# A change to a kernel

A Trainium2 kernel in raw Bass. Each change is traced through the code before it is run; then its result is given, and at the end why.

## The inputs

From the reference program:

~~~python
kernel_name = 'mk_gnn_preln_d1_gnn_r8_646952'
_drawn_inputs = setup_inputs
def setup_inputs(seed: int=0):
    np.random.seed(seed)
    _w = jnp.asarray
    def _rec_inputs():
        import jax
        import jax.numpy as jnp
        _gk = jax.random.key(seed)
        x = -0.000202 + 1 * jax.random.normal(jax.random.fold_in(_gk, 1), (12500, 64), jnp.float32)
        src = jax.random.randint(jax.random.fold_in(_gk, 2), (200000,), 0, 12500, jnp.int32)
        dst = jax.random.randint(jax.random.fold_in(_gk, 3), (200000,), 0, 12500, jnp.int32)
        _o = jnp.argsort(dst, stable=True)
        src = src[_o]
        dst = dst[_o]
        edge_attr_64 = -8.16379e-05 + 0.999858 * jax.random.normal(jax.random.fold_in(_gk, 12), (200000, 64), jnp.float32)
        return (x, src, dst, edge_attr_64)
    x, src, dst, edge_attr_64 = _rec_inputs()
    def _L0_gnn_setup():
        import jax, jax.numpy as jnp
        import numpy as np
        N_NODES = 12500
        N_EDGES = 200000
        IN_SIZE = 64
        OUT_SIZE = 64
        N_HEADS = 2
        NEG_SLOPE = 0.2
        BN_EPS = 1e-05
        key = jax.random.key(seed)
        ks = jax.random.split(key, 8)
        atom = jax.random.normal(ks[0], (N_NODES, IN_SIZE), dtype=jnp.float32)
        bond = jax.random.normal(ks[1], (N_EDGES, IN_SIZE), dtype=jnp.float32)
        W = jax.random.normal(ks[2], (IN_SIZE, OUT_SIZE * N_HEADS), dtype=jnp.float32) * 0.1
        attn_l = jax.random.normal(ks[3], (N_HEADS, OUT_SIZE), dtype=jnp.float32) * 0.1
        attn_r = jax.random.normal(ks[4], (N_HEADS, OUT_SIZE), dtype=jnp.float32) * 0.1
        bn_gamma = jnp.ones((OUT_SIZE,), dtype=jnp.float32)
        bn_beta = jnp.zeros((OUT_SIZE,), dtype=jnp.float32)
        src = jax.random.randint(ks[5], (N_EDGES,), 0, N_NODES, dtype=jnp.int32)
        dst = jax.random.randint(ks[6], (N_EDGES,), 0, N_NODES, dtype=jnp.int32)
        return {'atom': atom, 'bond': bond, 'W': W, 'attn_l': attn_l, 'attn_r': attn_r, 'bn_gamma': bn_gamma, 'bn_beta': bn_beta, 'src': src, 'dst': dst}
    _L0_gnn_all = _L0_gnn_setup()
    _L0_gnn_in = {k: v for k, v in _L0_gnn_all.items() if k in ('W', 'attn_l', 'attn_r', 'bn_gamma', 'bn_beta')}
    del _L0_gnn_all
    return {'x': x, 'src': src, 'dst': dst, 'edge_attr_64': edge_attr_64, 'L0_gnn_W': _L0_gnn_in['W'], 'L0_gnn_attn_l': _L0_gnn_in['attn_l'], 'L0_gnn_attn_r': _L0_gnn_in['attn_r'], 'L0_gnn_bn_gamma': _L0_gnn_in['bn_gamma'], 'L0_gnn_bn_beta': _L0_gnn_in['bn_beta']}
def setup_inputs(seed=0):
    import zlib
    import numpy as np
    out = dict(_drawn_inputs(seed))
    spreads = {'L0_gnn_bn_gamma': (1.0, 0.2), 'L0_gnn_bn_beta': (0.0, 0.1)}
    factors = {}
    for name, (base, spread) in spreads.items():
        noise = np.random.default_rng([zlib.crc32(name.encode()), seed]).standard_normal(out[name].shape)
        drawn = base * np.exp(spread * noise) if base else spread * noise
        out[name] = jnp.asarray(drawn.astype(out[name].dtype))
    for name, factor in factors.items():
        out[name] = (out[name] * factor).astype(out[name].dtype)
    return out
~~~

## The kernel

This version passes the check below. Parts that the changes do not touch are left out, as marked.

~~~python
import concourse.bass as bass
from concourse import mybir
from contextlib import ExitStack
N, E, F, H = 12500, 200000, 64, 2
P = 128
EPP = 2
GROUP = P * EPP
WIN = 32
CG = 16
CT = CG * EPP
NQ = 4
GQ, TQ = CG // NQ, CT // NQ
RAW = 2
CHUNK = CG * GROUP
NCH = -(-E // CHUNK)
# ... lines 16 to 27 left out
NP_, NB = 125, 100
assert NP_ * NB == N
PS = (0, 112, 125)
EW_ROWS = 12512
F1 = F + 1
BIG = 1.0e37
NEG_SLOPE, LN_EPS, BN_EPS = 0.2, 1e-5, 1e-5
# ... lines 35 to 37 left out
assert E % GT == 0 and N % GT == 0
NR = 2
ZBL = NP_ * NR
# ... lines 41 to 46 stand in the diff
def gnn_kernel(nc, x, src, dst, ea, w_l, gb_l, first_l, src_l, dst_l, dst_pad, base_l, base_q, ea_t, out):
    f32, i32 = mybir.dt.float32, mybir.dt.int32
    ALU, ACT, AX = mybir.AluOpType, mybir.ActivationFunctionType, mybir.AxisListType
    def view(ap, dims, off=0):
        return bass.AP(ap.tensor, ap.offset + off, [list(ap.ap[0])] + [list(d) for d in dims])
    with ExitStack() as ctx:
        def sb(name, shape, dt=f32):
            return ctx.enter_context(nc.sbuf_tensor(name, shape, dt))
        def sem(name):
            return ctx.enter_context(nc.semaphore(name))
# ... lines 57 to 59 left out
        state_tab = nc.dram_tensor("state_tab", (N, SROW), f32, kind="Internal").ap()
        acc = sb("acc", [P, H, NACC])
        accf = acc[:, :, :].rearrange("p h n -> p (h n)")
        GS, ES, BS = CT * FH, CT * F1, CG // 2 * GROUP
        XR = GS + ES + BS
        work = sb("work", [P, XR + NZ * NR * F])
        assert XR <= NZ * NR * F and (NCH - 1) % 2 == 0
        gat = [view(work[:, :], [[CG * FH, EPP], [FH, CG], [1, FH]], i * XR) for i in range(2)]
# ... lines 68 to 74 stand in the diff
        ohT = ohT_i[:, :, :].bitcast(f32)
        srcI = sb("srcI", [P, NCH, EPP, CG], i32)
        rel_i = sb("rel_i", [P, NCH, EPP, CG], i32)
# ... lines 78 to 81 left out
        elh = sb("elh", [P, 2, EPP, H, CG])
        raw_mv = sb("raw_mv", [P, 2, EPP, CG])
        ident = sb("ident", [P, P])
        ones = sb("ones", [P, P])
# ... lines 86 to 96 left out
        gb = sb("gb", [P, 2])
# ... lines 98 to 118 left out
        fmax = sb("fmax", [1, H, 1])
        fdif = sb("fdif", [1, H])
# ... lines 121 to 133 stand in the diff
        hrow = view(accf, [[FH, NB], [1, FH]], 2 * NB * F)
        o = 2 * NB * F + NB * FH
        drw_i = view(accf, [[GW, RG], [1, GW]], o).bitcast(i32)
        erg = view(accf, [[WIN * H, RG], [1, WIN * H]], o + RG * GW)
        taken = [o + RG * GW + RG * WIN * H]
# ... lines 139 to 154 left out
        odd = view(accf, [[GROUP, RG], [1, GROUP]], NB * F + RG * H * P)[0:RP]
        assert RG * (H * P + GROUP) <= NB * F
        odd_n, wide = lend(2), lend(RG)
        ln_a, ln_b, er = lend(NB), lend(NB), lend(NB, H)
# ... lines 159 to 165 stand in the diff
        bases = lend(NGP)[BP:BP + 1].bitcast(i32)
        CLEAR = [(taken[0], H * NACC), (0, NB * F), (NB * F, 2 * NB * F), (2 * NB * F, taken[0])]
# ... lines 168 to 185 left out
        pt = [ctx.enter_context(nc.psum_tensor(f"pt{i}", [P, 512], f32)) for i in range(2)]
        p_s = ctx.enter_context(nc.psum_tensor("p_s", [P, 512], f32))
        p_m = ctx.enter_context(nc.psum_tensor("p_m", [P, 512], f32))
        p_r = ctx.enter_context(nc.psum_tensor("p_r", [P, 512], f32))
        p_q = ctx.enter_context(nc.psum_tensor("p_q", [P, 512], f32))
        po = [ctx.enter_context(nc.psum_tensor(f"po{i}", [P, 512], f32)) for i in range(2)]
# ... lines 192 to 201 left out
        wb_ps = p_q[:, 0:H * F]
        far_m, far_r = (p_q[:, H * F + i * CT:H * F + (i + 1) * CT].rearrange("p (j g) -> p j g", j=EPP) for i in range(2))
        out_banks = [pt[0], pt[1], p_m, p_r, p_q, po[0], po[1]]
# ... lines 205 to 211 stand in the diff
        src_in = sem("src_in")
        dst_in = sem("dst_in")
# ... lines 214 to 220 left out
        gat_in = [[sem(f"gat_in{q}_{k}") for k in range(NQ)] for q in range(2)]
# ... lines 222 to 225 left out
        xres_in = sem("xres_in")
        out_in = sem("out_in")
        const_ok = sem("const_ok")
        ident_ok = sem("ident_ok")
# ... lines 230 to 253 left out
        v_steps = sem("v_steps")
        e_ok = sem("e_ok")
# ... lines 256 to 259 left out
        elh_ok = sem("elh_ok")
# ... lines 261 to 273 left out
        scaled_ok = sem("scaled_ok")
        sums_made = sem("sums_made")
        sums_added = sem("sums_added")
        z_made = sem("z_made")
        z_ok = sem("z_ok")
        zT_made = sem("zT_made")
        zT_ok = sem("zT_ok")
        bn_step = sem("bn_step")
        bn_sum = sem("bn_sum")
        bn_root = sem("bn_root")
        root_warm = sem("root_warm")
        bn_ok = sem("bn_ok")
        z_normed = sem("z_normed")
        z_back = sem("z_back")
        y_ok = sem("y_ok")
# ... lines 289 to 314 left out
        r_kept = sem("r_kept")
        tln_rep = view(accf, [[1, RG * H * P]], NB * F)
        def base_regs(c, g0, g1):
            return list(nc.values_load_multi_w_load_instructions(
                bases[0:1, c * CG + g0:c * CG + g1], engines=[mybir.EngineType.DVE], min_val=0, max_val=N,
                skip_runtime_bounds_check_because="bases was clamped to [0, N] when it was made")[1])
# ... lines 321 to 327 stand in the diff
        def gathers_upto(c, k):
            return sum(len(tiles_of(i, k)) for i in range(c % 2, c + 1, 2))
        def if_flag(eng, which):
            eng.wait_ge(flag_ok, 1)
# ... lines 332 to 338 stand in the diff
        def z_seen(c):
            return list(range(z_upto(c - 2), z_upto(c - 1)))
        HT = [(i, min(i + 4, NB // EPP)) for i in range(0, NB // EPP, 4)]
        HT_OF = [[n for n, (i, _) in enumerate(HT) if b0 <= i * EPP < b1] for b0, b1 in QS]
        assert all(EPP * HT[n][1] <= b1 for ns, (_, b1) in zip(HT_OF, QS) for n in ns)
        def hT(n):
            return view(onehot[:, :, :], [[NP_, 4], [1, NP_]], (n % 2) * 4 * P)
# ... lines 346 to 351 stand in the diff
            sp.dma_start(srcI[:, 0:RAW], src_l[:, 0:RAW]).then_inc(src0_in, 16)
            sp.dma_start(first[0:RP], first_l[:, :]).then_inc(first_in, 16)
            sp.dma_start(srcI[:, RAW:NCH], src_l[:, RAW:NCH]).then_inc(src_in, 16)
            sp.dma_start(drw_i[0:RP], bass.AP(dst_pad.tensor, 1, [[GROUP, RP], [RP * GROUP, RG], [1, GW]])).then_inc(drw_in, 16)
            def load_bond(c):
                if c >= 2:
                    sp.wait_ge(bond_turned, NQ * (c - 1))
                    sp.wait_ge(bond_scored, c - 1)
                sp.dma_start(bt[c % 2], ea_t[c]).then_inc(bt_in[c % 2], 16)
            def load_dst(c):
                if c >= 1:
                    sp.wait_ge(er_added, c)
                for a in range(CG // NB4):
                    sp.dma_start(ohT_i[a * WIN:(a + 1) * WIN, :, :].rearrange("p b e -> p (b e)"),
                                 bass.AP(dst_pad.tensor, 1 + c * CHUNK + a * NB4 * GROUP, [[0, WIN], [1, NB4 * GROUP]])).then_inc(near_in, 16)
# ... lines 367 to 374 left out
            for a in range(CG // NB4):
                sp.dma_start(base_4[a * WIN:(a + 1) * WIN].rearrange("p c b -> p (c b)"),
                             bass.AP(base_q.tensor, a * NCH * NB4, [[0, WIN], [1, NCH * NB4]])).then_inc(base_in, 16)
# ... lines 378 to 381 left out
            for p0, p1 in zip(PS, PS[1:]):
                sp.dma_start(er_tab[0:N * H].rearrange("(p b) -> p b", b=NB * H)[p0:p1],
                             er[p0:p1].rearrange("p b h -> p (b h)")).then_inc(ertab_in, 16)
            sp.dma_start(er_tab[N * H:(EW_ROWS + WIN) * H].rearrange("(p e) -> p e", p=1), zrow[:, :]).then_inc(ertab_in, 16)
            sp.wait_ge(ertab_in, 48)
            sp.dma_start(er_win[:, :], bass.AP(er_tab.tensor, 0, [[H, EW_ROWS], [1, WIN * H]])).then_inc(erwin_in, 16)
            sp.wait_ge(hrow_ok, len(QS))
            for p0, p1 in zip(PS, PS[1:]):
                sp.dma_start(h_tab.rearrange("(p b) f -> p b f", b=NB)[p0:p1], hrow[p0:p1]).then_inc(htab_in, 16)
            for c in range(1, NCH):
                if c >= 2:
# ... lines 393 to 401 stand in the diff
                             ).then_inc(q_cleared, 16)
                with sp.Fori(0, E // GT) as i:
# ... lines 404 to 410 left out
                with sp.Fori(0, N // GT) as b:
                    sp.wait_ge(q_state_turned, b + 1)
# ... lines 413 to 421 stand in the diff
        @block.gpsimd
        def _(pool):
            nc.gpsimd.iota(part_i[:, :], [[1, 1]], base=0, channel_multiplier=1).then_inc(const_ok, 1)
            nc.gpsimd.memset(ident[:, :], 0.0).then_inc(const_ok, 1)
            nc.gpsimd.iota(iota_i[:, :], [[1, WIN]], base=0, channel_multiplier=0).then_inc(const_ok, 1)
            pool.wait_ge(const_ok, 3)
            nc.gpsimd.affine_select(out=ident[:, :], in_=ident[:, :], compare_op=ALU.not_equal, fill=1.0, base=0,
                                    pattern=[[-1, P]], channel_multiplier=1).then_inc(ident_ok, 1)
# ... lines 430 to 434 left out
            def gather(c, k):
                q = c % 2
                if c >= 2:
                    pool.wait_ge(e_ok, NQ * (c - 2) + k + 1)
# ... lines 439 to 454 left out
            pool.wait_ge(src_in, 16)
            pool.wait_ge(htab_in, 32)
# ... lines 457 to 463 stand in the diff
                    pool.sem_clear(producer)
                at = bass.IndirectOffsetOnAxis
                pool.wait_ge(q_init, 1)
                nc.gpsimd.affine_select(out=g_below, in_=ones[0:GT, 0:GT], compare_op=ALU.is_gt, fill=0.0, base=0,
                                        pattern=[[-1, GT]], channel_multiplier=1).then_inc(q_free, 1)
                pool.wait_ge(q_cleared, 16)
                with pool.Fori(0, E // GT) as i:
                    wait_for(q_src, 16)
                    pool.indirect_dma_start(out=g_h, out_offset=None, in_=h_tab,
                                            in_offset=at(ap=g_src, axis=0)).then_inc(q_h, 16)
                    wait_for(q_dst, 16)
                    pool.indirect_dma_start(out=g_er, out_offset=None, in_=er_tab.rearrange("(n h) -> n h", h=H),
                                            in_offset=at(ap=g_dst, axis=0)).then_inc(q_er, 16)
                    pool.indirect_dma_start(out=g_old, out_offset=None, in_=state_tab,
                                            in_offset=at(ap=g_dst, axis=0)).then_inc(q_old, 16)
                    wait_for(q_new, 1)
                    pool.indirect_dma_start(out=state_tab, out_offset=at(ap=g_to, axis=0), in_=g_new, in_offset=None,
                                            bounds_check=N - 1, oob_is_err=False).then_inc(q_stored, 16)
# ... lines 482 to 484 left out
        def _(act):
            act.dma_start(wall[:, :, :], w_l[:, :, :]).then_inc(w_in, 16)
            act.dma_start(gb[:, :], gb_l[:, :]).then_inc(w_in, 16)
# ... lines 488 to 491 left out
            def square(i):
                b0, b1 = QS[i]
                act.wait_ge(ln_centred, i + 1)
                nc.scalar.activation(xln[0:NP_, b0:b1], tln[0:NP_, b0:b1], ACT.Square).then_inc(ln_squared, 1)
            def root(i):
                b0, b1 = QS[i]
                act.wait_ge(ln_var, i + 1)
                nc.scalar.activation(ln_b[0:NP_, b0:b1], ln_a[0:NP_, b0:b1], ACT.Sqrt).then_inc(ln_root, 1)
# ... lines 500 to 505 left out
            def keep_h(i):
                b0, b1 = QS[i]
                act.wait_ge(h_ok, i + 1)
                nc.scalar.activation(hrow[0:NP_, b0:b1, 0:F], xln[0:NP_, b0:b1], ACT.Copy).then_inc(hrow_ok, 1)
            def raw_squares(c):
# ... lines 511 to 513 left out
                nc.scalar.activation(g_var, g_var, ACT.Sqrt).then_inc(raw_root, 1)
# ... lines 515 to 532 left out
            for a, b in CLEAR[0:2]:
                nc.scalar.activation(accf[0:F1, a:b], view(zero1[0:F1, :], [[0, b - a]]), ACT.Copy).then_inc(acc_zeroed, 1)
            raw_squares(1)
# ... lines 536 to 548 stand in the diff
                    act.wait_ge(open_all, c)
                nc.scalar.activation(fexp[:, :], fdif[:, :], ACT.Exp).then_inc(open_exp, 1)
# ... lines 551 to 554 left out
                if c == 0:
                    act.wait_ge(lent_free, 1)
                    act.wait_ge(htab_in, 32)
                    act.wait_ge(ertab_in, 48)
# ... lines 559 to 579 stand in the diff
            def z_block(b, made, kept):
                before = [a for a in range(b) if z_bank(a) is z_bank(b)]
                if before:
                    pe.wait_ge(kept, before[-1] + 1)
                for r in range(NR):
                    for hd in range(H):
                        c0 = (r * H + hd) * F1
                        m = mm(z_bank(b)[0:NP_, c0:c0 + F1], view(acc[0:F1, hd, 0:1], [[NR, NP_]], b * ZBL + r),
                               wz[:, hd, :], start=True, stop=True)
                m.then_inc(made, 1)
            def z_turn(b, read, turned):
                pe.wait_ge(read, b + 1)
                nc.tensor.transpose(z_turned(b), zn[0:NP_, b % 2].rearrange("p r f -> p (r f)"), ident[0:NP_, 0:NP_]
                                    ).then_inc(turned, 1)
            def er_table():
                for n, (i0, i1) in enumerate(HT):
                    pe.wait_ge(h_ok, 1 + [n in ns for ns in HT_OF].index(True))
# ... lines 597 to 612 left out
            pe.wait_ge(ident_ok, 1)
# ... lines 614 to 618 left out
            def turn(c, k):
# ... lines 620 to 622 left out
                if n >= 2:
                    pe.wait_ge(e_ok, n - 1)
# ... lines 625 to 642 left out
            def far_scores(c):
                pe.wait_ge(elh_ok, NQ * (c + 1))
                for j in range(EPP):
                    m = mm(sT_ps[:, j * P:(j + 1) * P], elh[:, c % 2, j, :, :].rearrange("p h g -> p (h g)"), ident[:, :],
                           start=False, stop=True, skip_group_check=True)
                m.then_inc(scores_made, 1)
# ... lines 649 to 655 left out
            mm(odd_ps, ones[0:RP, :], odd_n[0:RP, 0:1], start=True, stop=True).then_inc(odd_sum, 1)
            pe.wait_ge(erg_spread, 1)
            pe.wait_ge(e_ok, NQ)
            for g in range(RG):
                if g >= 2:
                    pe.wait_ge(own_ok, g - 1)
                for hd in range(H):
                    m = mm(pt[g % 2][:, hd * RP:(hd + 1) * RP], tln_rep[0:RP, (g * H + hd) * P:(g * H + hd + 1) * P],
                           ident[0:RP, 0:RP], start=True, stop=True)
                m.then_inc(erg_turned, 1)
# ... lines 666 to 683 stand in the diff
                    for b in new_z:
                        pe.wait_ge(sums_added, 2 * c)
                        z_block(b, z_made, zT_ok)
                pe.wait_ge(scans_ok, c + 1)
                mm(row_ps, ones[0:R2, 0:1], ends[:, :, :].rearrange("p i r -> p (i r)"), start=True, stop=True
                   ).then_inc(ends_turned, 1)
                if RAW <= c + 1 < NCH:
# ... lines 691 to 694 left out
                for i, t in enumerate((cin, cout)):
                    m = mm(cc_ps[:, i:i + 1], t[:, :, :].rearrange("p h g -> p (h g)"), ones[0:1, 0:1],
# ... lines 697 to 699 left out
                mm(fb_ps, ones[0:1, 0:F1], fexp[:, :], start=True, stop=True).then_inc(open_all, 1)
                pe.wait_ge(p_ok, c + 1)
                for j in range(EPP):
                    m = nc.tensor.transpose(p_e[:, :, j, :], pT[:, j * P:(j + 1) * P], ident[0:R2, 0:R2])
# ... lines 704 to 720 stand in the diff
                if RAW <= c + 1 < NCH:
# ... lines 722 to 732 stand in the diff
                       start=True, stop=True).then_inc(q_scores, 1)
                    pe.wait_ge(q_terms, i + 1)
                    mm(p_m[0:GT, 0:H * F1], g_same, g_u.rearrange("p h f -> p (h f)"),
                       start=True, stop=True).then_inc(q_sum, 1)
                pe.sem_inc(q_state_turned, 1)
                with pe.Fori(0, N // GT) as b:
                    pe.wait_ge(q_state_in, b * 16 + 16)
                    pe.wait_ge(q_state_ok, b + 1)
                    for hd in range(H):
                        m = mm(p_r[0:F1, hd * GT:(hd + 1) * GT], g_old[:, H + hd * F1:H + (hd + 1) * F1],
                               ident[0:GT, 0:GT], start=True, stop=True)
                    m.then_inc(q_state_turned, 1)
                pe.wait_ge(q_done, 1)
# ... lines 746 to 765 stand in the diff
            v = nc.vector
            done = [v_steps, 0]
            def step(ins):
                done[1] += 1
                ins.then_inc(done[0], 1)
                dve.wait_ge(done[0], done[1])
            def also(ins):
                done[1] += 1
                ins.then_inc(done[0], 1)
            def signal(s):
                dve.sem_inc(s, 1)
            step(v.memset(ones[:, :], 1.0))
# ... lines 778 to 780 left out
            step(v.memset(wpair[:, :, :, :], 0.0))
            step(v.memset(own[:, :, :], 0.0))
# ... lines 783 to 788 stand in the diff
                step(v.memset(edge[q][:, :, :, F:F1], 1.0))
            def make_e(c, k):
                q, g = c % 2, slice(GQ * k, GQ * (k + 1))
                dve.wait_ge(gat_in[q][k], 16 * gathers_upto(c, k))
                v.tensor_copy(elh[:, q, :, :, g], view(gat[q], [[CG * FH, EPP], [1, H], [FH, GQ]], GQ * k * FH + F)
                              ).then_inc(elh_ok, 1)
                dve.wait_ge(bond_turned, NQ * c + k + 1)
                v.tensor_tensor(edge[q][:, :, g, 0:F], gat[q][:, :, g, 0:F],
                                pt[k % 2][:, :].rearrange("p (j g f) -> p j g f", j=EPP, g=GQ), ALU.add
                                ).then_inc(e_ok, 1)
# ... lines 799 to 818 left out
            def centre(i):
                b0, b1 = QS[i]
# ... lines 821 to 826 left out
            def variance(i):
                b0, b1 = QS[i]
# ... lines 829 to 832 left out
            def normed(i):
                b0, b1 = QS[i]
# ... lines 835 to 907 left out
            def make_onehot(c):
                step(v.tensor_tensor(onehot[:, :, :], view(iota, [[0, CT], [1, WIN]]),
                                     view(rel[:, c], [[1, CT], [0, WIN]]), ALU.is_equal))
            def make_near(c):
# ... lines 912 to 914 left out
                v.tensor_tensor(er_st[:, :, :, :], view(er_own[:, c], [[H, NB4], [1, H], [0, CG]]),
                                view(own[:, :, :], [[CG, NB4], [0, H], [1, CG]]), ALU.mult).then_inc(near_ok, 1)
# ... lines 917 to 936 left out
            for g in range(RG):
                dve.wait_ge(erg_turned, g + 1)
                for r in range(CG // NB4):
                    w = slice(r * WIN, (r + 1) * WIN)
                    step(v.tensor_copy(er_own[w, g * CR:(g + 1) * CR], view(pt[g % 2][w, :], [[CG, CR], [1, NB4], [RP, H]],
                                                                            r * NB4)))
                signal(own_ok)
            make_near(0)
            signal(lent_free)
# ... lines 946 to 956 stand in the diff
                step(v.tensor_tensor(n, view(z, [[H * F1, NR], [F1, H], [1, F]]),
# ... lines 958 to 982 stand in the diff
                step(v.tensor_tensor_scan(view(bw, [[-1, GROUP]], GROUP - 1), view(pen[:, :], [[-1, GROUP]], GROUP),
                                          view(sL, [[-1, GROUP]], GROUP - 1), -BIG, ALU.add, ALU.max))
                v.tensor_tensor(ends[:, 0:2, :], view(ident[0:R2, :], [[0, 2], [1, R2]]),
                                view(scans[:, :], [[1, 2], [0, R2]], GROUP - 1), ALU.mult).then_inc(scans_ok, 1)
                step(v.tensor_tensor(mx[:, :], fw, bw, ALU.max))
                if RAW <= c + 1 < NCH:
                    make_e(c + 1, 0)
# ... lines 990 to 1001 left out
                step(v.tensor_tensor(cout[:, :, :], head_in[:, :, 1:CG + 1],
                                     rows[:, CONNB, :].rearrange("p (h g) -> p h g", h=H), ALU.add))
                signal(carry_ok)
                step(v.tensor_tensor(fmax[:, :, :], cin[:, :, 0:1], head_in[:, :, 0:1], ALU.max))
                step(v.tensor_tensor(fdif[:, :], cin[:, :, 0], fmax[:, :, 0], ALU.subtract))
                signal(open_diff)
                dve.wait_ge(carry_turned, c + 1)
                step(v.tensor_copy(cc[:, :], cc_ps))
                step(v.scalar_tensor_tensor(mx[:, :], pen_first[:, :], cc[:, 0:1], mx[:, :], ALU.add, ALU.max))
# ... lines 1011 to 1027 stand in the diff
                    penalties(c + 1)
                if c == 0:
                    dve.wait_ge(acc_zeroed, len(CLEAR))
                dve.wait_ge(open_all, c + 1)
                at = acc[0:F1, :, bass.ds(base[0], 1)]
                step(v.tensor_tensor(at, at, fb_ps.unsqueeze(2), ALU.mult))
                for g in range(sums_of(c)[-1][1]):
                    for i, (g0, _) in enumerate(sums_of(c)):
# ... lines 1036 to 1051 stand in the diff
                run(v.memset(g_init[:, H:SROW], 0.0))
                run(v.memset(g_e[:, F:F1], 1.0))
                signal(q_init)
                with dve.Fori(0, E // GT) as i:
# ... lines 1056 to 1092 left out
                    for hd in range(H):
                        c0 = H + hd * F1
                        run(v.scalar_tensor_tensor(g_new[:, c0:c0 + F1], g_old[:, c0:c0 + F1], g_ex[:, H + hd:H + hd + 1],
                                                   p_m[0:GT, hd * F1:(hd + 1) * F1], ALU.mult, ALU.add))
                    signal(q_new)
                signal(q_state_ok)
                dve.wait_ge(zT_ok, NZ)
                with dve.Fori(0, N // GT) as b:
                    dve.wait_ge(q_state_turned, b + 2)
                    run(v.tensor_copy(acc[0:F1, :, bass.ds(b * GT, GT)],
                                      p_r[0:F1, 0:H * GT].rearrange("p (h n) -> p h n", h=H)))
# ... lines 1104 to 1136 stand in the diff
                step(v.scalar_tensor_tensor(xres[0:NP_, b0:b1], view(out_banks[n % len(out_banks)][0:NP_, :],
                                                                     [[NR * F, b1 - b0], [1, NR * F]]), 0.0,
                                            xres[0:NP_, b0:b1], ALU.max, ALU.add))
                signal(y_ok)
# ... lines 1141 to 1176 left out
~~~

## The check

Each version is built for the chip and then run in the instruction-level simulator with its race detector on. The run must end, and the outputs must be finite and agree with the reference within bounds. A version can fail by a data race, a semaphore race, a deadlock, NaN or inf, wrong values, a read of memory that it has not written, or a refusal by the build. The simulator fills memory that was never written with NaN and refuses most reads of bytes that still belong to an earlier tile.

## Change 1, to the kernel above

~~~diff
--- before.py
+++ after.py
@@ -41,6 +41,7 @@
 NZ = N // ZBL
 assert NZ * ZBL == N
 LAG = 2
+BN6 = 6
 ZIN = NZ - 1
 def z_upto(c):
     return max(0, min(c - LAG + 1 + 2 * (c == NCH - 1), ZIN))
@@ -68,7 +69,7 @@
         edge = [view(work[:, :], [[CG * F1, EPP], [F1, CG], [1, F1]], i * XR + GS) for i in range(2)]
         bt = [view(work[:, :], [[GROUP, CG // 2], [1, GROUP]], i * XR + GS + ES) for i in range(2)]
         xres = view(work[:, :], [[NR * F, NZ], [1, NR * F]], XR)
-        zT = view(accf, [[ZBL, NZ], [1, NP_]])
+        zT = view(accf, [[NP_, NZ], [1, NP_]])
         onehot = sb("onehot", [P, CT, WIN])
         scaled = sb("scaled", [P, CT, H, WIN])
         ohT_i = sb("ohT_i", [P, NB4, GROUP], i32)
@@ -121,13 +122,13 @@
         fexp = sb("fexp", [1, H])
         rden = sb("rden", [P, NR, H])
         zw = sb("zw", [P, NR, H, F])
-        zd = sb("zd", [P, NR, F])
         zn = sb("zn", [P, 2, NR, F])
-        zz = sb("zz", [P, NR, F])
-        col = sb("col", [P, 6])
-        MU, VAR, STD, REC, SCALE, SHIFT = (slice(i, i + 1) for i in range(6))
-        zmean = sb("zmean", [P, NR, F])
-        zdev = sb("zdev", [P, NR, F])
+        stats = sb("stats", [P, NZ, BN6])
+        fold = sb("fold", [P, 2, P])
+        eps1 = sb("eps1", [P, 1])
+        col = sb("col", [P, 9])
+        BOTH, MU, AVG, DEV, VAR, STD, SCALE, SHIFT = (slice(a, b) for a, b in ((0, 2), (2, 3), (3, 4), (4, 5), (5, 6), (6, 7),
+                                                                              (7, 8), (8, 9)))
         xln = view(accf, [[F, NB], [1, F]])
         tln = view(accf, [[F, NB], [1, F]], NB * F)
         GW = GROUP + 1
@@ -159,7 +160,6 @@
         g_mean, g_var = raw_mv[:, 0], raw_mv[:, 1]
         base_b, base_4 = lend(NGP).bitcast(i32), lend(NCH, NB4).bitcast(i32)
         prod = view(scaled[:, :, :, :], [[CG * F, EPP], [F, CG], [1, F]])
-        mu = scaled[:, 0, :, :].rearrange("p h w -> p (h w)")
         due = lend(3, NCH - LAG)[BP:BP + 1]
         due_all = lend(NCH - LAG).bitcast(i32)
         due_i = due_all[BP:BP + 1]
@@ -205,7 +205,7 @@
         QS = [(0, 24), (24, 48), (48, 72), (72, 100)]
         TURN = [(b, min(b + 4, NZ)) for b in range(0, NZ, 4)]
         AFF = [(0, 4), (4, 8), (8, 16), (16, 24), (24, 36), (36, NZ)]
-        OUT = [(0, 16), (16, 32), (32, 44), (44, NZ)]
+        OUT = [(0, 4), (4, 16), (16, 28), (28, 40), (40, NZ)]
         x_in = [sem(f"x_in{i}") for i in range(len(QS))]
         w_in = sem("w_in")
         src0_in = sem("src0_in")
@@ -321,7 +321,14 @@
         def groups_in(c):
             return min(CG, NGR - c * CG)
         def sums_of(c):
-            return [(0, 8), (8, groups_in(c))]
+            if c < NCH - 1:
+                return [(0, 8), (8, CG)]
+            return [(g, min(g + 4, groups_in(c))) for g in range(0, groups_in(c), 4)]
+        def sum_home(c, g):
+            if c < NCH - 1:
+                return po[g // 8], (g % 8) * H * WIN
+            return (po[0], po[1], pt[1], p_s)[g // 4], (g % 4) * H * WIN
+        SUMS = 2 * (NCH - 1) + len(sums_of(NCH - 1))
         def tiles_of(c, k):
             return [(j, g) for g in range(k * GQ, (k + 1) * GQ) for j in range(EPP)
                     if (c * CG + g) * GROUP + j * P < E]
@@ -332,7 +339,7 @@
             r = nc.values_load(flag, engines=[which], min_val=0, max_val=1)
             return eng.If(r != 0)
         def z_bank(b):
-            return {NZ - 4: po[0], NZ - 3: po[1], NZ - 1: po[0]}.get(b, p_q)
+            return {NZ - 4: po[0], NZ - 3: pt[0], NZ - 1: po[0]}.get(b, p_q)
         assert z_upto(NCH - 2) == NZ - 4
         def z_turned(b):
             return z_bank(b)[:, NR * H * F1:NR * H * F1 + NP_]
@@ -346,6 +353,7 @@
         def ht_bank(n):
             return view(pt[n % 2][:, :], [[NP_, 4], [1, NP_]])
         ENG = mybir.EngineType
+        y_rows = out.rearrange("(p b r) f -> p b (r f)", p=NP_, r=NR)
         block = ctx.enter_context(nc.Block())
         @block.sync
         def _(sp):
@@ -393,9 +401,10 @@
                     load_bond(c)
                 load_dst(c)
             sp.wait_ge(sums_made, 2 * (NCH - 1))
+            sp.wait_ge(elh_ok, NQ * NCH)
             for p0, p1 in zip(PS, PS[1:]):
-                sp.dma_start(xres[p0:p1], x.rearrange("(b p r) f -> p b (r f)", p=NP_, r=NR)[p0:p1]).then_inc(xres_in, 16)
-            sp.wait_ge(sums_added, 2 * NCH)
+                sp.dma_start(xres[p0:p1], x.rearrange("(p b r) f -> p b (r f)", p=NP_, r=NR)[p0:p1]).then_inc(xres_in, 16)
+            sp.wait_ge(sums_added, SUMS)
             with if_flag(sp, ENG.SP):
                 sp.wait_ge(q_init, 1)
                 sp.dma_start(state_tab.rearrange("(p b) c -> p b c", p=GT), view(g_init, [[0, N // GT], [1, SROW]])
@@ -413,9 +422,7 @@
                     sp.dma_start(g_old, state_tab[bass.ds(b * GT, GT), :]).then_inc(q_state_in, 16)
             for i, (b0, b1) in enumerate(OUT):
                 sp.wait_ge(y_ok, 1 + [t1 for _, t1 in TURN].index(b1))
-                for p0, p1 in zip(PS, PS[1:]):
-                    sp.dma_start(out.rearrange("(b p r) f -> p b (r f)", p=NP_, r=NR)[p0:p1, b0:b1],
-                                 xres[p0:p1, b0:b1]).then_inc(out_in, 16)
+                sp.dma_start(y_rows[0:PS[1], b0:b1], xres[0:PS[1], b0:b1]).then_inc(out_in, 16)
             sp.wait_ge(htab_in, 32)
             sp.wait_ge(erwin_in, 16)
             sp.wait_ge(out_in, 32 * len(OUT))
@@ -457,7 +464,7 @@
             for c in range(RAW, NCH):
                 for k in range(NQ):
                     gather(c, k)
-            pool.wait_ge(sums_added, 2 * NCH)
+            pool.wait_ge(sums_added, SUMS)
             with if_flag(pool, ENG.Pool):
                 def wait_for(producer, count):
                     pool.wait_ge(producer, count)
@@ -536,13 +543,12 @@
             def z_keep(b, turned, kept):
                 act.wait_ge(turned, b + 1)
                 nc.scalar.activation(zT[:, b, :], z_turned(b), ACT.Copy).then_inc(kept, 1)
-            for c in range(NCH):
+            def chunk(c):
                 if c == NCH - 1:
                     z_keep(NZ - 5, zT_made, zT_ok)
-                    z_keep(NZ - 4, zT_made, zT_ok)
                 act.wait_ge(scores_made, c + 1)
                 nc.scalar.activation(s_raw[:, :], sT_ps, ACT.Copy).then_inc(scores_ok, 1)
-                for b in z_seen(c) if c < NCH - 1 else [NZ - 3]:
+                for b in z_seen(c) if c < NCH - 1 else [NZ - 4]:
                     z_keep(b, zT_made, zT_ok)
                 act.wait_ge(open_diff, c + 1)
                 if c:
@@ -559,21 +565,31 @@
                     for a, b in CLEAR[2:]:
                         nc.scalar.activation(accf[0:F1, a:b], view(zero1[0:F1, :], [[0, b - a]]), ACT.Copy
                                              ).then_inc(acc_zeroed, 1)
-            z_keep(NZ - 2, zT_made, zT_ok)
-            z_keep(NZ - 1, zT_made, zT_ok)
+            def closing():
+                chunk(NCH - 1)
+                for b in range(NZ - 3, NZ):
+                    z_keep(b, zT_made, zT_ok)
+            for c in range(NCH - 1):
+                chunk(c)
             with if_flag(act, ENG.Activation):
+                closing()
                 with act.Fori(0, E // GT) as i:
                     act.wait_ge(q_diff, i + 1)
                     nc.scalar.activation(g_ex, g_dif, ACT.Exp).then_inc(q_exp, 1)
                 for b in range(NZ):
                     z_keep(b, r_turned, r_kept)
+            with act.Else():
+                closing()
             nc.scalar.activation(fexp[:, 0:1], ones[0:1, 0:1], ACT.Sqrt).then_inc(root_warm, 1)
-            act.wait_ge(bn_step, 3)
-            nc.scalar.activation(col[:, STD], col[:, VAR], ACT.Sqrt).then_inc(bn_root, 1)
+            act.wait_ge(bn_step, 2)
+            nc.scalar.activation(col[:, STD], col[:, VAR], ACT.Sqrt, bias=eps1[:, :]).then_inc(bn_root, 1)
             act.wait_ge(bn_ok, 1)
             for b0, b1 in AFF:
-                nc.scalar.activation(zT[:, b0:b1, :], zT[:, b0:b1, :], ACT.Identity, bias=col[:, SHIFT],
-                                     scale=col[:, SCALE]).then_inc(z_normed, 1)
+                part_z = view(accf, [[NZ, NP_], [1, b1 - b0]], b0)
+                nc.scalar.activation(part_z, part_z, ACT.Identity, bias=col[:, SHIFT], scale=col[:, SCALE]).then_inc(z_normed, 1)
+            for i, (b0, b1) in enumerate(OUT):
+                act.wait_ge(y_ok, 1 + [t1 for _, t1 in TURN].index(b1))
+                act.dma_start(y_rows[PS[1]:NP_, b0:b1], xres[PS[1]:NP_, b0:b1]).then_inc(out_in, 16)
         @block.tensor
         def _(pe):
             mm = nc.tensor.matmul
@@ -666,18 +682,19 @@
             near_scores(0)
             for k in range(NQ):
                 turn(1, k)
-            for c in range(NCH):
+            def chunk(c):
                 new_z = range(z_upto(c - 1), z_upto(c)) if c >= LAG else range(0)
                 if c == NCH - 1:
                     pe.wait_ge(sums_added, 2 * c)
                     z_block(NZ - 4, z_made, zT_ok)
+                    z_turn(NZ - 5, z_ok, zT_made)
+                    pe.wait_ge(e_ok, NQ * c + NQ - 1)
                     z_block(NZ - 3, z_made, zT_ok)
-                    z_turn(NZ - 5, z_ok, zT_made)
+                far_scores(c)
+                for b in z_seen(c) if c < NCH - 1 else [NZ - 4]:
+                    z_turn(b, z_ok, zT_made)
+                if c == NCH - 1:
                     z_block(NZ - 2, z_made, zT_ok)
-                    z_turn(NZ - 4, z_ok, zT_made)
-                far_scores(c)
-                for b in z_seen(c) if c < NCH - 1 else [NZ - 3]:
-                    z_turn(b, z_ok, zT_made)
                 if RAW <= c + 1 < NCH:
                     turn(c + 1, 0)
                 if c < NCH - 1:
@@ -704,17 +721,19 @@
                 m.then_inc(p_turned, 1)
                 if RAW <= c + 1 < NCH:
                     turn(c + 1, 2)
-                pe.wait_ge(scaled_ok, c + 1)
+                if c == NCH - 1:
+                    z_turn(NZ - 3, z_ok, zT_made)
+                    pe.wait_ge(zT_ok, NZ - 3)
                 pe.wait_ge(e_ok, NQ * (c + 1))
-                if c == NCH - 1:
-                    pe.wait_ge(zT_ok, NZ - 2)
-                for g0, g1 in sums_of(c):
+                for i, (g0, g1) in enumerate(sums_of(c)):
+                    if g0 == 0 or c == NCH - 1:
+                        pe.wait_ge(scaled_ok, c + 1 + i)
                     if c and g0 % 8 == 0:
                         pe.wait_ge(sums_added, 2 * (c - 1) + g0 // 8 + 1)
-                    bank = po[g0 // 8]
                     for g in range(g0, g1):
+                        bank, w0 = sum_home(c, g)
                         for j in range(EPP):
-                            m = mm(bank[0:F1, (g % 8) * H * WIN:(g % 8 + 1) * H * WIN], edge[c % 2][:, j, g, :],
+                            m = mm(bank[0:F1, w0:w0 + H * WIN], edge[c % 2][:, j, g, :],
                                    scaled[:, j * CG + g, :, :].rearrange("p h w -> p (h w)"),
                                    start=(j == 0), stop=(j == EPP - 1))
                     m.then_inc(sums_made, 1)
@@ -722,11 +741,16 @@
                     turn(c + 1, 3)
                 if c + 1 < NCH:
                     near_scores(c + 1)
-            z_turn(NZ - 2, z_ok, zT_made)
-            pe.wait_ge(sums_added, 2 * NCH)
-            z_block(NZ - 1, z_made, zT_ok)
-            z_turn(NZ - 1, z_ok, zT_made)
+            def closing():
+                chunk(NCH - 1)
+                pe.wait_ge(sums_added, SUMS)
+                z_block(NZ - 1, z_made, zT_ok)
+                z_turn(NZ - 2, z_ok, zT_made)
+                z_turn(NZ - 1, z_ok, zT_made)
+            for c in range(NCH - 1):
+                chunk(c)
             with if_flag(pe, ENG.PE):
+                closing()
                 with pe.Fori(0, E // GT) as i:
                     pe.wait_ge(q_diag, i + 1)
                     mm(p_s[0:GT, 0:H * GT], ones[0:GT, 0:GT], g_diag.rearrange("p h e -> p (h e)"),
@@ -746,20 +770,18 @@
                 for b in range(NZ):
                     z_block(b, r_made, r_kept)
                     z_turn(b, r_ok, r_turned)
-            every, mean, dev = p_s[:, 0:F], p_s[:, F:F + 1], p_s[:, F + 1:F + 2]
-            pairs = zz[0:NP_].rearrange("p r f -> p (r f)")
+            with pe.Else():
+                closing()
             pe.wait_ge(bn_step, 1)
-            mm(every, ones[0:NP_, :], zz[0:NP_, 0, :], start=True, stop=True)
-            mm(mean, pairs, ones[0:NP_, 0:1], start=True, stop=True).then_inc(bn_sum, 1)
-            pe.wait_ge(bn_step, 2)
-            mm(dev, pairs, ones[0:NP_, 0:1], start=True, stop=True).then_inc(bn_sum, 1)
+            mm(p_s[:, 0:2], fold[:, 0, :], col[:, BOTH], start=True, stop=True)
+            mm(p_s[:, 2:3], fold[:, 1, :], col[:, 0:1], start=True, stop=True).then_inc(bn_sum, 1)
             for n, (b0, b1) in enumerate(TURN):
                 pe.wait_ge(z_normed, 1 + [b0 < a1 for _, a1 in AFF].index(True))
                 if n >= len(out_banks):
                     pe.wait_ge(y_ok, n - len(out_banks) + 1)
                 for b in range(b0, b1):
                     m = nc.tensor.transpose(out_banks[n % len(out_banks)][0:NP_, (b - b0) * NR * F:(b - b0 + 1) * NR * F],
-                                            zT[:, b, :], ident[:, :])
+                                            view(accf, [[NZ, NP_]], b), ident[:, :])
                 m.then_inc(z_back, 1)
         @block.vector
         def _(dve):
@@ -783,6 +805,7 @@
             for r in range(CG // NB4):
                 step(v.memset(view(own[r * WIN:(r + 1) * WIN, 0, :], [[CG + 1, NB4]], r * NB4), 1.0))
             step(v.memset(wz[:, :, :], 0.0))
+            step(v.memset(eps1[:, :], BN_EPS))
             step(v.memset(tail_in[:, :, 0:1], -BIG))
             step(v.memset(head_in[:, :, CG:CG + 1], -BIG))
             for q in range(2):
@@ -946,11 +969,14 @@
             normalise(1)
             for k in range(NQ):
                 make_e(1, k)
-            step(v.memset(zmean[:, :, :], 0.0))
-            step(v.memset(zdev[:, :, :], 0.0))
+            dve.wait_ge(ident_ok, 1)
+            step(v.tensor_tensor(fold[:, 0, :].rearrange("p (r f) -> p r f", r=NR), view(ident[:, :], [[0, NR], [1, F]]),
+                                 view(ident[:, :], [[0, NR], [1, F]], F), ALU.add))
+            step(v.tensor_scalar(fold[:, 0, :], fold[:, 0, :], 1.0 / NR, None, ALU.mult))
+            step(v.tensor_tensor(fold[:, 1, :], ident[:, :], fold[:, 0, :], ALU.subtract))
             def z_block(b, made, read, turned):
                 z = z_bank(b)[0:NP_, :]
-                n, zb, d = zw[0:NP_], zn[0:NP_, b % 2], zd[0:NP_]
+                n, zb = zw[0:NP_], zn[0:NP_, b % 2]
                 dve.wait_ge(made, b + 1)
                 step(v.tensor_scalar(rden[0:NP_], view(z, [[H * F1, NR], [F1, H]], F), 1e-30, float(H), ALU.max, ALU.mult))
                 step(v.reciprocal(rden[0:NP_], rden[0:NP_]))
@@ -958,25 +984,27 @@
                                      view(rden[0:NP_, 0, :], [[H, NR], [1, H], [0, F]]), ALU.mult))
                 if b >= 2:
                     dve.wait_ge(turned, b - 1)
-                step(v.tensor_tensor(zb, n[:, :, 0, :], n[:, :, 1, :], ALU.add))
-                signal(read)
-                step(v.tensor_tensor(d, zb, zmean[0:NP_], ALU.subtract))
-                step(v.scalar_tensor_tensor(zmean[0:NP_], d, 1.0 / (b + 1), zmean[0:NP_], ALU.mult, ALU.add))
-                step(v.tensor_tensor(n[:, :, 0, :], zb, zmean[0:NP_], ALU.subtract))
-                step(v.tensor_tensor(d, d, n[:, :, 0, :], ALU.mult))
-                step(v.tensor_tensor(zdev[0:NP_], zdev[0:NP_], d, ALU.add))
-            for c in range(NCH):
-                zs = z_seen(c)
-                if c == NCH - 1:
-                    zs += range(z_upto(c - 1), z_upto(c))
-                    while len(zs) > 2:
-                        z_block(zs.pop(0), z_made, z_ok, zT_made)
-                if c >= RAW:
+                v.tensor_tensor(zb, n[:, :, 0, :], n[:, :, 1, :], ALU.add).then_inc(read, 1)
+            def z_stat(b, kept):
+                dve.wait_ge(kept, b + 1)
+                also(v.bn_stats(stats[:, b, :], zT[:, b, :]))
+            def chunk(c):
+                last = c == NCH - 1
+                if last:
+                    make_onehot(c)
+                    base = base_regs(c, 0, CG)
+                    make_e(c, NQ - 2)
+                    z_block(NZ - 4, z_made, z_ok, zT_made)
+                    z_stat(NZ - 5, zT_ok)
                     make_e(c, NQ - 1)
-                if zs:
-                    z_block(zs.pop(0), z_made, z_ok, zT_made)
-                make_onehot(c)
-                base = base_regs(c, 0, 4)
+                    z_block(NZ - 3, z_made, z_ok, zT_made)
+                else:
+                    if c >= RAW:
+                        make_e(c, NQ - 1)
+                    for b in z_seen(c):
+                        z_block(b, z_made, z_ok, zT_made)
+                    make_onehot(c)
+                    base = base_regs(c, 0, 4)
                 dve.wait_ge(scores_ok, c + 1)
                 step(v.scalar_tensor_tensor(sL, s_raw[:, :], NEG_SLOPE, s_raw[:, :], ALU.mult, ALU.max))
                 also(v.tensor_tensor_scan(fw, pen[:, 0:GROUP], sL, -BIG, ALU.add, ALU.max))
@@ -1011,17 +1039,28 @@
                 step(v.scalar_tensor_tensor(mx[:, :], pen_last[:, :], cc[:, 1:2], mx[:, :], ALU.add, ALU.max))
                 v.tensor_tensor(sdif[:, :], sL, mx[:, :], ALU.subtract).then_inc(diff_ok, 1)
                 also(v.tensor_copy(tail_in[:, :, 0:1], tail_in[:, :, CG:CG + 1]))
-                base += base_regs(c, 4, 8)
+                if not last:
+                    base += base_regs(c, 4, 8)
                 dve.wait_ge(p_turned, c + 1)
                 if c:
                     dve.wait_ge(sums_made, 2 * c)
-                v.tensor_tensor(scaled[:, :, :, :], view(onehot[:, :, :], [[WIN, CT], [0, H], [1, WIN]]),
-                                view(p_m[:, 0:H * CT], [[1, CT], [CT, H], [0, WIN]]), ALU.mult).then_inc(scaled_ok, 1)
-                base += base_regs(c, 8, CG)
+                if last:
+                    for g0, g1 in sums_of(c):
+                        for j in range(EPP):
+                            t0, n = j * CG + g0, g1 - g0
+                            part_ok = v.tensor_tensor(scaled[:, t0:t0 + n, :, :], view(onehot[:, t0:t0 + n, :], [[WIN, n], [0, H], [1, WIN]]),
+                                                      view(p_m[:, t0:t0 + 1], [[1, n], [CT, H], [0, WIN]]), ALU.mult)
+                        part_ok.then_inc(scaled_ok, 1)
+                else:
+                    v.tensor_tensor(scaled[:, :, :, :], view(onehot[:, :, :], [[WIN, CT], [0, H], [1, WIN]]),
+                                    view(p_m[:, 0:H * CT], [[1, CT], [CT, H], [0, WIN]]), ALU.mult).then_inc(scaled_ok, 1)
+                    base += base_regs(c, 8, CG)
                 if c + 1 < NCH:
                     make_near(c + 1)
-                for b in zs:
-                    z_block(b, z_made, z_ok, zT_made)
+                if c == NCH - 2:
+                    z_block(NZ - 5, z_made, z_ok, zT_made)
+                for b in z_seen(c) if not last else []:
+                    z_stat(b, zT_ok)
                 if RAW <= c + 1 < NCH:
                     make_e(c + 1, 1)
                 if c + 1 < NCH:
@@ -1036,16 +1075,27 @@
                         if g == g0:
                             dve.wait_ge(sums_made, 2 * c + i + 1)
                     at = acc[0:F1, :, bass.ds(base[g], WIN)]
-                    w0 = (g % 8) * H * WIN
-                    step(v.tensor_tensor(at, at, po[g // 8][0:F1, w0:w0 + H * WIN].rearrange("p (h w) -> p h w", h=H),
+                    bank, w0 = sum_home(c, g)
+                    step(v.tensor_tensor(at, at, bank[0:F1, w0:w0 + H * WIN].rearrange("p (h w) -> p h w", h=H),
                                          ALU.add))
                     if g + 1 in [g1 for _, g1 in sums_of(c)]:
                         signal(sums_added)
-                    if g == 7 and RAW <= c + 1 < NCH:
+                    if g == 7 and RAW <= c + 1 < NCH - 1:
                         make_e(c + 1, 2)
-            for b in range(ZIN, NZ):
-                z_block(b, z_made, z_ok, zT_made)
+            def closing():
+                chunk(NCH - 2)
+                chunk(NCH - 1)
+                z_block(NZ - 2, z_made, z_ok, zT_made)
+                z_stat(NZ - 4, zT_ok)
+                z_stat(NZ - 3, zT_ok)
+                z_block(NZ - 1, z_made, z_ok, zT_made)
+                z_stat(NZ - 2, zT_ok)
+                z_stat(NZ - 1, zT_ok)
+            for c in range(NCH - 2):
+                chunk(c)
+            reached = done[1]
             with if_flag(dve, ENG.DVE):
+                closing()
                 def run(_):
                     dve.drain()
                 run(v.memset(g_init[:, 0:H], -BIG))
@@ -1104,33 +1154,24 @@
                     signal(q_state_ok)
                 signal(q_done)
                 usual, done[:] = list(done), [r_steps, 0]
-                step(v.memset(zmean[:, :, :], 0.0))
-                step(v.memset(zdev[:, :, :], 0.0))
                 for b in range(NZ):
                     z_block(b, r_made, r_ok, r_turned)
+                    z_stat(b, r_kept)
+                dve.wait_ge(done[0], done[1])
                 done[:] = usual
-            def over_r(t):
-                step(v.tensor_tensor(zz[0:NP_], view(t[0:NP_, 0], [[0, NR], [1, F]]), view(t[0:NP_, 1], [[0, NR], [1, F]]),
-                                     ALU.add))
-                signal(bn_step)
-            over_r(zmean)
-            dm = zd[0:NP_]
+            done[1] = reached
+            with dve.Else():
+                closing()
+            dve.wait_ge(done[0], done[1])
+            v.bn_aggr(col[:, BOTH], stats[:, :, :].rearrange("p b s -> p (b s)")).then_inc(bn_step, 1)
             dve.wait_ge(bn_sum, 1)
-            also(v.tensor_scalar(col[:, MU], p_s[:, F:F + 1], 1.0 / ZBL, None, ALU.mult))
-            step(v.tensor_scalar(mu, p_s[:, 0:F], 1.0 / ZBL, None, ALU.mult))
-            step(v.tensor_tensor(dm, zmean[0:NP_], view(mu[0:NP_], [[0, NR], [1, F]]), ALU.subtract))
-            step(v.tensor_tensor(dm, dm, dm, ALU.mult))
-            step(v.scalar_tensor_tensor(zdev[0:NP_], dm, float(NZ), zdev[0:NP_], ALU.mult, ALU.add))
-            over_r(zdev)
-            dve.wait_ge(bn_sum, 2)
-            step(v.tensor_scalar(col[:, VAR], p_s[:, F + 1:F + 2], 1.0 / N, BN_EPS, ALU.mult, ALU.add))
-            signal(bn_step)
+            step(v.tensor_copy(col[:, 2:5], p_s[:, 0:3]))
+            v.scalar_tensor_tensor(col[:, VAR], col[:, DEV], col[:, DEV], col[:, AVG], ALU.mult, ALU.add).then_inc(bn_step, 1)
+            step(v.tensor_scalar(col[:, MU], col[:, MU], -1.0, None, ALU.mult))
             dve.wait_ge(bn_root, 1)
-            step(v.reciprocal(col[:, REC], col[:, STD]))
-            step(v.tensor_tensor(col[:, SCALE], col[:, REC], gb[:, 0:1], ALU.mult))
-            step(v.tensor_tensor(col[:, REC], col[:, MU], col[:, SCALE], ALU.mult))
-            step(v.tensor_tensor(col[:, SHIFT], gb[:, 1:2], col[:, REC], ALU.subtract))
-            signal(bn_ok)
+            step(v.reciprocal(col[:, SCALE], col[:, STD]))
+            step(v.tensor_tensor(col[:, SCALE], col[:, SCALE], gb[:, 0:1], ALU.mult))
+            v.scalar_tensor_tensor(col[:, SHIFT], col[:, SCALE], col[:, MU], gb[:, 1:2], ALU.mult, ALU.add).then_inc(bn_ok, 1)
             dve.wait_ge(xres_in, 32)
             for n, (b0, b1) in enumerate(TURN):
                 dve.wait_ge(z_back, n + 1)
~~~

### Trace

1. Hunks in order.
- `BN6 = 6`; `zT` block step `ZBL` becomes `NP_`.
- Welford tiles and `mu` go; `stats`, `fold`, `eps1` and a 9-column `col` arrive.
- `OUT` has five ranges.
- `sums_of`, `sum_home`, `SUMS`: the last chunk sums in fours into `po[0]`, `po[1]`, `pt[1]`, `p_s`.
- `z_bank(NZ-3)` becomes `pt[0]`.
- SP: waits `elh_ok`; `xres` and `y_rows` use `(p b r)`; it stores partitions 0..111 only.
- Pool waits `SUMS`.
- ACT, PE, DVE: `closing()` in both If arms; z order changes.
- ACT: Sqrt with bias, strided `part_z`, stores of partitions 112..124.
- PE: `fold` matmuls, strided output transposes.
- DVE: `z_stat`, split `scaled_ok`, `make_e(last, 2)` moved, `bn_aggr`.

2. Numbers: CHUNK 4096, NCH 49, last c = 48, ZBL 250, NZ 50. With 782 groups the last chunk has 14: `sums_of` = (0,4), (4,8), (8,12), (12,14), SUMS = 100. `z_upto(47)` = 46, `z_seen(47)` = [44].

3. Does compact `zT` overwrite live `acc`? Block b lands in `accf` [125b, 125b+125), head-0 columns of nodes below 250(b+1), whose z blocks are already read: `z_keep` waits `turned` ≥ b+1, behind DVE's read of `z_made`. Block 0 overwrites nodes 0..124, which PE's `z_block(0)` has consumed. In the fallback, the refill of `acc` follows `dve.wait_ge(zT_ok, NZ)`.

4. Node mapping. `zT[r*64+f, b, p]` holds node 250b+2p+r at column j = 125b+p, so node = 2j+r. The transpose for block b' reads columns 50p'+b', giving node 100p'+2b'+r, which is `(p b r)` with b = 50. `part_z` covers columns 50p+b for b in [b0, b1), and each TURN range lies inside the AFF range holding its b0: (4,8) in (4,8), (20,24) in (16,24), (32,36) in (24,36), (48,50) in (36,50). OUT ends 4, 16, 28, 40, 50 are TURN ends. `out_in`: 5 SP plus 5 ACT stores give 160 = 32·5.

5. Statistics. Each of the 50 `bn_stats` groups has 125 columns; their even/odd halves differ by one element, and the Trainium skill does not say how `bn_aggr` weights them. `fold[:,0]` is 0.5 where k ≡ m mod 64, so `p_s[:,0:2]` = mean of means, mean of variances; `fold[:,1]` gives mean_m minus their average. VAR = DEV² + AVG is the pooled variance of two equal halves. SHIFT = SCALE·(−MU) + beta. Both matmuls overwrite separate columns. `bn_step`: 1 at `bn_aggr`, 2 at VAR, matching PE's 1 and ACT's 2. The in-place negation of MU touches column 2 only; the unwaited VAR op reads 3 and 4. `fold` is written after `ident_ok`, `eps1` under `step`.

6. Deadlock in the last chunk? DVE order: block 45 (in chunk 47), `make_e(48,2)`, block 46, stat 45, `make_e(48,3)`, block 47, the chunk, then 48, stats, 49. PE: block 46, turn 45, `e_ok` ≥ 195, block 47, `far_scores`, turn 46, block 48. Block 45 is made in PE chunk 47 after `sums_added` ≥ 94. Stat 45 needs `zT_ok` 46, from ACT's first `z_keep(45)`, after turn 45. `e_ok` 195 is `make_e(48,2)`. `far_scores` needs `elh_ok` 196, from `make_e(48,3)`. Block 48 in `p_q` waits `zT_ok` ≥ 46. Turn 47 needs `z_ok` 48, early on DVE. Block 49 waits `zT_ok` ≥ 47 and `sums_added` 100. DVE block 49 waits `turned` ≥ 48. No cycle. ACT keeps 47 only after its chunk, and nothing in that chunk needs `zT_ok` 48.

7. Banks of the last chunk. `pt[0]` is last read by `make_e(48,2)`, and `pe.wait_ge(e_ok, NQ * c + NQ - 1)` precedes block 47. `pt[1]` is last read by `make_e(48,3)`, closed by `e_ok` ≥ 196. `po[0]` sums follow `zT_ok` ≥ 47; DVE's read of block 46 precedes turn 46. `po[1]` is covered by `sums_added` ≥ 96 at the chunk's head. DVE reading `pt[0]` for block 47 precedes turn 47, which precedes ACT's copy. What `sT_ps`, `row_ps`, `cc_ps`, `fb_ps` and `p_e` alias is left out, so the `p_s` sums for groups 12..13 cannot be checked; `fb_ps` is read by DVE after `scaled_ok` 52 is raised, which would collide if it sat in `p_s`.

8. `scaled_ok` reaches 48 after chunk 47, then 49..52; PE waits 49+i. Each increment rides on the j = 1 instruction only, while PE also reads the j = 0 part, which carries no increment. DVE's queue is strict FIFO by the Trainium skill's PSUM page; whether the later increment is accepted as covering the earlier write is open. DVE waits `sums_made` 97..100 and signals `sums_added` at g = 3, 7, 11, 13. `base_regs(48, 0, CG)` loads 16 registers at once, the total held before in three parts.

9. Same-engine hazards from the dropped `step` on `zb = n0 + n1`: it now increments only `read`, and DVE never waits on `z_ok`. The next block rewrites `zw` (write after read) after two `step` waits on `rden`, and after `turned` ≥ b−1 only later. In the main loop, DVE waits `zT_ok` ≥ b+1 in `z_stat(b)`, which follows turn b, which follows `z_ok` b+1. Block 45 is followed by block 46 before stat 45, with no such wait. Likewise 47 then 48 is covered through `sums_made`, since PE waited `z_ok` 48 first; 46 then 47: stat 45 implies only `z_ok` 46, not the read in block 46 (`z_ok` 47). Both are write-after-read on one in-order engine with several awaited instructions between.

10. `also(v.bn_stats)` mixes with `step` on `v_steps`; `dve.wait_ge(done[0], done[1])` precedes `bn_aggr`. `done[1] = reached` restores the count for the Else arm, and both arms end on the same value because the fallback counts on `r_steps`. In the fallback, `z_keep(b, r_turned, r_kept)` rewrites `zT` after `q_done`, signalled behind drains.

11. `xres` load: it overlays `gat[1]`, `edge[1]`, `bt[1]` (chunk 47) at XR and beyond. `sums_made` ≥ 96 covers `edge[1]`; `elh_ok` ≥ 196 follows `make_e(47,3)` on DVE, and `e_ok` of those precedes chunk 47's sums. `make_onehot(48)` at the chunk's head follows `sums_made` ≥ 96 waited in chunk 47's adds, so the earlier `onehot` read is finished. `if_flag` now comes earlier; where `flag_ok` is raised is left out; `due` spans NCH − LAG chunks.

12. Weighing. Counts, mappings and waits agree, and no fault certain on every schedule appears in the printed lines. Possible faults, ranked: a bank or byte clash on `p_s` from unseen aliases, the single increment for two `scaled` writes. The riskiest printed access is the `pt[0]` write of block 47, closed by `pe.wait_ge(e_ok, NQ * c + NQ - 1)`. The forecast is a pass, with a data race the likeliest alternative.

Verdict before the run: it passes the check (chance of passing: 57 in 100).

### Result

The version passed the check. It also gave the right result on a Trainium2 chip.

## Why change 1 passed

A near version failed with a data race:

~~~text
PsumBankConflict: PSUM bank conflict (core 0): DVE READ(po0) and the earlier PE WRITE(po0) both use PSUM bank 6, partitions 0-31, and nothing orders them: the earlier instruction is PE instruction #3677 and engine DVE is only synchronized with PE instructions through #3669.
Prior Instruction I-11510 :  PE Matmult out=[dt.float32@po0_set+448:[[512, 65], [1, 64]]] in=[dt.float32@scaled_set+1472:[[2048, 128], [1, 64]], dt.float32@work_set+3607:[[12640, 128], [1, 65]]] start_tensor_calc=False stop_tensor_calc=True tile_size=(128, 128) tile_position=(0, 0)  update:S[sums_made]++1
[cut]
~~~

From that version to this one:

~~~diff
--- before.py
+++ after.py
@@ -325,4 +325,8 @@
                 return [(0, 8), (8, CG)]
             return [(g, min(g + 4, groups_in(c))) for g in range(0, groups_in(c), 4)]
+        def sum_home(c, g):
+            if c < NCH - 1:
+                return po[g // 8], (g % 8) * H * WIN
+            return (po[0], po[1], pt[1], p_s)[g // 4], (g % 4) * H * WIN
         SUMS = 2 * (NCH - 1) + len(sums_of(NCH - 1))
         def tiles_of(c, k):
@@ -727,8 +731,8 @@
                     if c and g0 % 8 == 0:
                         pe.wait_ge(sums_added, 2 * (c - 1) + g0 // 8 + 1)
-                    bank = po[g0 // 8]
                     for g in range(g0, g1):
+                        bank, w0 = sum_home(c, g)
                         for j in range(EPP):
-                            m = mm(bank[0:F1, (g % 8) * H * WIN:(g % 8 + 1) * H * WIN], edge[c % 2][:, j, g, :],
+                            m = mm(bank[0:F1, w0:w0 + H * WIN], edge[c % 2][:, j, g, :],
                                    scaled[:, j * CG + g, :, :].rearrange("p h w -> p (h w)"),
                                    start=(j == 0), stop=(j == EPP - 1))
@@ -1072,6 +1076,6 @@
                             dve.wait_ge(sums_made, 2 * c + i + 1)
                     at = acc[0:F1, :, bass.ds(base[g], WIN)]
-                    w0 = (g % 8) * H * WIN
-                    step(v.tensor_tensor(at, at, po[g // 8][0:F1, w0:w0 + H * WIN].rearrange("p (h w) -> p h w", h=H),
+                    bank, w0 = sum_home(c, g)
+                    step(v.tensor_tensor(at, at, bank[0:F1, w0:w0 + H * WIN].rearrange("p (h w) -> p h w", h=H),
                                          ALU.add))
                     if g + 1 in [g1 for _, g1 in sums_of(c)]:
~~~

The weakest place is the last chunk's sums, now made in four parts while DVE adds earlier parts into `acc`. PE starts part i on `pe.wait_ge(scaled_ok, c + 1 + i)`. Its `sums_added` waits in that chunk (96 at the head, 95 at g0 = 0, 96 at g0 = 8) reach only the previous chunk's adds, so PE can write groups 4..7 while DVE reads groups 0..3.

The near version kept `bank = po[g0 // 8]`, which puts both parts in `po[0]`. The message's PE write is `po0_set+448`, and (7 % 8)·2·32 = 448: group 7, the instruction that raises `sums_made` for the second part. DVE is synchronized only through #3669, eight PE instructions earlier, and groups 4..7 take eight matmuls. The adds of groups 4..7 wait for `sums_made` ≥ 98, which #3677 itself raises, so the DVE read is an add of groups 0..3, after `sums_made` ≥ 97 only. The columns are disjoint, but the Trainium skill's PSUM page states that two engines on one bank × quadrant at the same time collide whatever the addresses, with mostly wrong reads and status 1004; the message likewise names the bank and the partitions, not shared columns.

In earlier chunks those lines are safe: a part of eight groups fills a whole bank, so DVE reads it after its last write.

The passing version restores one bank per part: `(po[0], po[1], pt[1], p_s)[g // 4]`. `pt[1]` is free after `pe.wait_ge(e_ok, NQ * (c + 1))` = 196, `po[1]` after `sums_added` ≥ 96. What else lies in `p_s` is left out.

The trace in hindsight. Step 7 carried the pass by freeing `po[0]`, `po[1]`, `pt[0]` and `pt[1]`, but the trace never asked why each part needs a bank of its own; step 12 named the `pt[0]` write as riskiest, whereas the near run points at `sum_home`.

The simulator pass settles two doubts for the checker: the `p_s` aliases (step 7) and the single `scaled_ok` increment for two writes (step 8). The right values settle the `bn_aggr` weighting (step 5) within bounds. Steps 2 (782 groups), 7 (aliases) and 11 (`flag_ok`) rested on left-out lines.

To carry over. When a matmul stage is split into finer parts so that the reader starts earlier, check that each part has its own PSUM bank or that the writer waits for the earlier part's reads; disjoint columns of one bank × quadrant still collide.
